# A change to a kernel

A Trainium2 kernel in Tile. Each change is traced through the code before it is run; then its result is given, and at the end why.

## The inputs

From the reference program:

~~~python
kernel_name = 'mk_perceiver_d2_seqx_r4_0c5ecc'
~~~

The reference program's inputs, by name, type and shape:

~~~text
x: float32 [16, 64, 256]
ctx_768: float32 [16, 1601, 192]
L0_xattn_wq: float32 [256, 256]
L0_xattn_bq: float32 [256]
L0_xattn_wk: float32 [192, 256]
L0_xattn_bk: float32 [256]
L0_xattn_wv: float32 [192, 256]
L0_xattn_bv: float32 [256]
L0_xattn_wo: float32 [256, 256]
L0_xattn_bo: float32 [256]
L0_attn_norm_w: float32 [256]
L0_attn_Wq: float32 [256, 1024]
L0_attn_Wkv: float32 [256, 1024]
L0_attn_Wout: float32 [512, 256]
L0_attn_q_gamma: float32 [16, 64]
L0_attn_k_gamma: float32 [8, 64]
L0_ffn_w1: float32 [256, 1024]
L0_ffn_b1: float32 [1024]
L0_ffn_w2: float32 [1024, 256]
L0_ffn_b2: float32 [256]
L1_xattn_Wq: float32 [256, 512]
L1_xattn_Wk: float32 [192, 512]
L1_xattn_Wv: float32 [192, 512]
L1_xattn_Wo: float32 [512, 256]
L1_xattn_bo: float32 [256]
L1_attn_t_k: float32 [256, 256]
L1_attn_t_v: float32 [256, 256]
L1_attn_t_q: float32 [256, 256]
L1_attn_W1: float32 [64, 256]
L1_attn_b1: float32 [64]
L1_attn_W2: float32 [256, 64]
L1_attn_b2: float32 [256]
L1_ffn_ln_gamma: float32 [256]
L1_ffn_ln_beta: float32 [256]
L1_ffn_router_w: float32 [8, 256]
L1_ffn_gate_up_w: float32 [8, 1536, 256]
L1_ffn_down_w: float32 [8, 256, 768]
L1_ffn_shared_gate_up_w: float32 [512, 256]
L1_ffn_shared_down_w: float32 [256, 256]
~~~

## The kernel

This version passes the check below. Parts that the changes do not touch are left out, as marked.

~~~python
import math
from contextlib import ExitStack
import concourse.bass as bass
import concourse.tile as tile
from concourse import mybir
from concourse._compat import with_exitstack
from concourse.bass_utils import run_bass_kernel_spmd
from concourse.masks import make_identity
F32 = mybir.dt.float32
I32 = mybir.dt.int32
BF16 = mybir.dt.bfloat16
AF = mybir.ActivationFunctionType
ALU = mybir.AluOpType
AX = mybir.AxisListType
PSUM = bass.MemoryType.PSUM
P = 128
B, N, D = 16, 64, 256
NT = B * N // P
S, DC = 1601, 192
# ... lines 20 to 22 left out
SP = NCH * P
# ... lines 24 to 27 left out
NE, FE, FS = 8, 768, 256
WE = 2 * 2 * FE + FE // P * D
CAP = B * N
SPARE = NE * CAP
BLOCKS = 15
XW = D + 2
# ... lines 34 to 40 stand in the diff
    -2.10102402082508e-06,
    -5.69250639462346e-05,
    -7.34990630326855e-04,
    -2.95459980854025e-03,
    -1.60960333262415e-02,
# ... lines 46 to 55 left out
class Perceiver:
    def __init__(self, tc, ctx, a, out):
        self.tc, self.nc, self.a, self.out = tc, tc.nc, a, out
        self.pool = ctx.enter_context(tc.tile_pool(name="resident", bufs=1))
        self.small = ctx.enter_context(tc.tile_pool(name="small", bufs=4))
        self.turn = 0
    def evacuate(self, out, in_):
        self.turn += 1
        if self.turn % 2:
            self.nc.vector.tensor_copy(out, in_)
        else:
            self.nc.scalar.copy(out, in_)
    def load(self, pool, shape, src, tag):
        t = pool.tile(shape, F32, tag=tag, name=tag)
        self.nc.sync.dma_start(t, src)
        return t
    def token_tiles(self):
        return [self.pool.tile([P, D], F32, tag=f"xn{t}", name=f"xn{t}") for t in range(NT)]
    def transposed_tiles(self):
        return [
            self.pool.tile([P, 2, 512], F32, tag=f"xt{h}", name=f"xt{h}") for h in range(2)
        ]
    def inverse_root(self, out, in_):
        self.nc.scalar.activation(in_, in_, AF.Sqrt)
        self.nc.vector.reciprocal(out, in_)
    def layernorm(self, src, out):
        nc = self.nc
        mv = self.small.tile([P, NT, 2], F32, tag="mv", name="mv", bufs=2)
        for t in range(NT):
            st = self.small.tile([P, 6], F32, tag="st", name="st")
            nc.vector.bn_stats(st, src[t])
            nc.vector.bn_aggr(mv[:, t, :], st)
        var = self.small.tile([P, NT], F32, tag="var", name="var", bufs=2)
        nc.vector.tensor_scalar(var, mv[:, :, 1], LN_EPS, None, ALU.add)
        rs = self.small.tile([P, NT], F32, tag="rs", name="rs", bufs=2)
        self.inverse_root(rs, var)
        for t in range(NT):
            nc.vector.tensor_scalar(
                out[t], src[t], mv[:, t, 0:1], rs[:, t : t + 1], ALU.subtract, ALU.mult
            )
    def transpose(self, psum, src, out, scale=None, bias=None):
        nc = self.nc
        for h in range(2):
            for c in range(2):
                ps = psum.tile([P, 512], F32, tag="tr", name="tr")
                for i in range(4):
                    nc.tensor.transpose(
                        ps[:, i * P : (i + 1) * P], src[4 * h + i][:, c * P : (c + 1) * P], self.ident
                    )
                to = out[h][:, c, :]
                if scale is not None and bias is not None:
                    nc.vector.tensor_scalar(
                        to, ps, scale[:, c : c + 1], bias[:, c : c + 1], ALU.mult, ALU.add
                    )
                elif scale is not None:
                    nc.vector.tensor_scalar(to, ps, scale[:, c : c + 1], None, ALU.mult)
                elif bias is not None:
                    nc.vector.tensor_scalar(to, ps, bias[:, c : c + 1], None, ALU.add)
                else:
                    self.evacuate(to, ps)
    def add_rows(self, row):
        for t in range(NT):
            self.nc.gpsimd.tensor_tensor(self.x[t], self.x[t], self.rows[:, row, :], ALU.add)
    def accumulate(self, ps, pairs):
        n = len(pairs)
        for i, (lhsT, rhs) in enumerate(pairs):
            self.nc.tensor.matmul(ps, lhsT, rhs, start=i == 0, stop=i == n - 1)
    def start(self):
        nc, a, pool = self.nc, self.a, self.pool
        self.x = []
        for t in range(NT):
            xt = pool.tile([P, D], F32, tag=f"x{t}", name=f"x{t}")
            nc.sync.dma_start(xt, a["x"][t * P : (t + 1) * P, :])
            self.x.append(xt)
        self.cols = self.load(pool, [P, C_END], a["cols"], "cols")
        self.ident = pool.tile([P, P], F32, tag="ident", name="ident")
        make_identity(nc, self.ident)
        self.rows = pool.tile([P, 3, D], F32, tag="rows", name="rows")
# ... lines 134 to 141 left out
        self.wo = self.load(pool, [P, 2, D], a["x0_wo"].rearrange("(k p) n -> p k n", p=P), "wd")
    def cross0(self):
        nc, tc, a = self.nc, self.tc, self.a
        units = 2 * B
        with ExitStack() as ctx:
            sb = ctx.enter_context(tc.tile_pool(name="c0", bufs=2))
            one = ctx.enter_context(tc.tile_pool(name="c0q", bufs=1))
            ps_s = ctx.enter_context(tc.tile_pool(name="c0s", bufs=1, space=PSUM))
# ... lines 150 to 153 left out
            mask = one.tile([P, 2], F32, tag="mask", name="mask")
# ... lines 155 to 177 left out
                    ps = ps_p.tile([P, 512], F32, tag="tr", name="kv")
# ... lines 179 to 203 left out
                made = [ps_p.tile([P, 512], F32, tag="tr", name="kv") for _ in parts]
# ... lines 205 to 227 left out
                made = [ps_p.tile([P, 4, P], F32, tag="tr", name="kv") for _ in groups]
# ... lines 229 to 255 left out
            def scores(u, pp, n, later):
                lo, hi = SCORES[n]
                s = ps_s.tile([P, 2, 512], F32, tag="s", name="s")
                for i in range(2):
                    r = slice(32 * (2 * pp + i), 32 * (2 * pp + i) + 32)
                    nc.tensor.matmul(
                        s[:, i, : hi - lo],
                        q[u % 2][r, u // 2, :],
                        kts[u % 3][r, lo:hi],
                        start=True,
                        stop=True,
                    )
                later()
                if n == 0:
                    mxs[u, pp] = self.small.tile([P, 2, 4], F32, tag="mx", name="mx")
                nc.vector.tensor_reduce(
                    mxs[u, pp][:, :, n : n + 1], s[:, :, : hi - lo], AX.X, ALU.max
                )
            def maxima(u, pp):
                nm = self.small.tile([P, 2], F32, tag="nm", name="nm")
                nc.vector.tensor_reduce(nm, mxs.pop((u, pp)), AX.X, ALU.max, negate=True)
                to = parts[pp][:, 2 * pp : 2 * pp + 2, :]
# ... lines 278 to 289 left out
            def weights_fill(u, pp, n):
                lo, hi = CHUNKS[n]
                w = ps_s.tile([P, 2, 4, P], F32, tag="w", name="w")
                rows = [slice(32 * j, 32 * j + 32) for j in (2 * pp, 2 * pp + 1)]
# ... lines 294 to 314 left out
            def weights_exp(u, pp, n, w):
                lo, hi = CHUNKS[n]
                if (u, n) not in pts:
                    pts[u, n] = sb.tile([P, 4, 4, P], F32, tag="pt", name="pt", bufs=3)
                nc.scalar.activation(
                    pts[u, n][:, 2 * pp : 2 * pp + 2, : hi - lo, :], w[:, :, : hi - lo, :], AF.Exp
                )
            def weigh(u, n):
                if n == 0:
                    os[u] = ps_s.tile([P, P], F32, tag="o", name="o")
                lo, hi = CHUNKS[n]
                pt, vt = pts.pop((u, n)), vts[u % 2]
                for k in range(lo, hi):
                    w = chunk_rows(k)
                    for e in range(2):
                        for j in range(4):
                            nc.tensor.matmul(
                                os[u][32 * j : 32 * j + 32, e * N : (e + 1) * N],
                                vt[:w, k, 2 * j + e, :],
                                pt[:w, j, k - lo, e * N : (e + 1) * N],
# ... lines 335 to 338 left out
                if n == 3:
                    sums[u] = sb.tile([P, P], F32, tag="os", name="os")
                    nc.scalar.copy(sums[u], os.pop(u))
            def finish(u):
                b, c = u // 2, u % 2
                ps = ps_s.tile([P, 4, 32], F32, tag="x", name="x")
                nc.tensor.transpose(ps.rearrange("p j d -> p (j d)"), sums.pop(u), self.ident)
                den = self.small.tile([P, 4], F32, tag="den", name="den")
                nc.vector.reciprocal(den, ps[:, :, 16])
                to = att[b // 2][N * (b % 2) : N * (b % 2) + N, c * P : (c + 1) * P]
                to = to.rearrange("p (j e d) -> p j e d", j=4, e=2)
                for e in range(2):
                    r = slice(N * e, N * e + N)
                    nc.vector.tensor_tensor(
                        to[:, :, e, :],
                        ps[r, :, :16],
# ... lines 355 to 360 stand in the diff
            with tc.manual_schedule():
                load(0)
                load(1)
                for t in range(-4, 8 * units + 13):
                    made = []
                    def fill(t=t, made=made):
                        if d := due(t, 10):
                            u, m = d
                            made.append((u, (m + 1) % 2, m // 2))
                            made.append(weights_fill(*made[0]))
                    if d := due(t, 0):
                        scores(d[0], d[1] % 2, d[1] // 2, fill)
                    else:
                        fill()
                    if made:
                        weights_exp(*made[0], made[1])
# ... lines 377 to 382 left out
                            maxima(d[0], pp)
                        if (d := due(t, 8 + pp)) and d[1] == 0:
                            maxima_by_row(d[0], pp)
                    if (d := due(t, 20)) and d[1] == 0:
# ... lines 387 to 401 stand in the diff
        self.skv = self.load(
# ... lines 403 to 598 stand in the diff
        self.yk = self.load(pool, [P, 4, D], a["x1_wkt"].rearrange("(k p) n -> p k n", p=P), "wb")
        self.yv = self.load(
            pool, [DH, 2, 512], a["x1_wv"].rearrange("(k p) n -> p k n", p=DH), "wc"
        )
        self.yo = self.load(pool, [P, 4, D], a["x1_wo"].rearrange("(k p) n -> p k n", p=P), "wd")
    def cross1(self, ps_m, scan, early):
        nc, tc, a = self.nc, self.tc, self.a
        units = 4 * B
        with ExitStack() as ctx:
            sb = ctx.enter_context(tc.tile_pool(name="c1", bufs=2))
            one = ctx.enter_context(tc.tile_pool(name="c1q", bufs=1))
            ps_s = ctx.enter_context(tc.tile_pool(name="c1s", bufs=2, space=PSUM))
            ps_w = ctx.enter_context(tc.tile_pool(name="c1w", bufs=2, space=PSUM))
# ... lines 612 to 621 stand in the diff
                rest = sb.tile([P, SA], F32, tag="ctr", name="ctr")
                nc.sync.dma_start(main, a["ctx_m"][b, :, :S])
                nc.sync.dma_start(rest, a["ctx_r"][b])
                cts[b] = main, rest
                full = (NCH - 1) * P
                nc.sync.dma_start(
                    cns[b % 2][:, : NCH - 1, :DC],
                    a["ctx"][b, :full, :].rearrange("(k p) d -> p k d", p=P),
                )
                nc.sync.dma_start(cns[b % 2][: S - full, NCH - 1, :DC], a["ctx"][b, full:, :])
            def queries(t):
                tok = slice((t % 4) * P, (t % 4 + 1) * P)
                m = ps_m.tile([P, 4, P], F32, tag="tr", name="m")
                for c in range(4):
                    self.accumulate(
                        m[:, c, :],
                        [
                            (self.yq[:, k, c * P : (c + 1) * P], xt[t // 4][:, k, tok])
# ... lines 640 to 642 left out
                qts[t] = sb.tile([P, 4, P], F32, tag="qt", name="qt")
                self.evacuate(qts[t], m)
            def queries_by_width(t, h):
                if h == 0:
                    qws[t] = sb.tile([P, 2, 2, 8, N], F32, tag="qw", name="qw")
                r = slice((h % 2) * 64, (h % 2) * 64 + 64)
                m = ps_m.tile([P, 2, P], F32, tag="tr", name="m")
                for i in range(2):
                    nc.tensor.matmul(
                        m[:, i, :],
                        self.yk[r, h // 2, i * P : (i + 1) * P],
                        qts[t][r, h // 2, :],
# ... lines 655 to 668 left out
            def scores_main(v):
                ss[v] = [ps_s.tile([P, 2, 512], F32, tag="s", name=f"s{n}") for n in range(2)]
# ... lines 671 to 678 left out
            def scores_rest(v):
                for n, (lo, hi) in enumerate(PARTS):
                    r = slice((n % 2) * 64, (n % 2) * 64 + 64)
                    at = 0 if n < 2 else 401
# ... lines 683 to 689 left out
            def weights(v):
                s0, s1 = ss.pop(v)
                mx = self.small.tile([P, 2], F32, tag="mx", name="mx")
# ... lines 693 to 702 left out
            def transposed(v, n):
                if n == 0:
                    pts[v] = sb.tile([P, NCH, P], F32, tag="pt", name="pt")
# ... lines 706 to 712 left out
                copy = nc.scalar.copy if n % 2 else nc.vector.tensor_copy
                copy(pts[v][:w, ks[0] : ks[-1] + 1, :], t[:w, : len(ks), :])
            def weigh(v):
                pt, cn = pts.pop(v), cns[v // 4 % 2]
# ... lines 717 to 724 left out
                den = self.small.tile([P, 1], F32, tag="den1", name="den1")
# ... lines 726 to 728 left out
            def sums_by_width(v):
                b, j = divmod(v, 4)
                if v % 8 == 0:
                    uts[b // 2] = sb.tile([DH, 2, 8, 2, N], F32, tag="ut", name="ut")
                m = ps_m.tile([DH, 2, P], F32, tag="tr", name="m")
                for i in range(2):
                    nc.tensor.transpose(m[:, i, :], us[v][:, i * DH : (i + 1) * DH], self.ident)
                for i in range(2):
                    self.evacuate(
                        uts[b // 2][:, i, 2 * j : 2 * j + 2, b % 2, :],
                        m[:, i, :].rearrange("p (e q) -> p e q", e=2),
                    )
            def values(t):
                m = ps_m.tile([P, 4, P], F32, tag="tr", name="m")
# ... lines 743 to 753 left out
                ats[t] = sb.tile([P, 4, P], F32, tag="at", name="at")
                self.evacuate(ats[t], m)
            def output(t):
                m = ps_m.tile([P, D], F32, tag="tr", name="m")
                self.accumulate(m, [(ats[t][:, k, :], self.yo[:, k, :]) for k in range(4)])
                nc.vector.tensor_tensor(self.x[t], m, self.x[t], ALU.add)
                scan.ready = t + 1
# ... lines 761 to 826 left out
        def psum(name):
            return ps_m.tile([P, 512], F32, tag="tr", name=name)
# ... lines 829 to 831 left out
            var = self.small.tile([P, 1], F32, tag="var1", name="var1")
            nc.vector.tensor_scalar(var, mv[:, 1:2], LN_EPS, None, ALU.add)
            xs = sb.tile([P, D], F32, tag="xs", name="xs")
# ... lines 835 to 978 left out
        xt = self.xt
        before = one.tile([P, P], F32, tag="before", name="before")
# ... lines 981 to 991 left out
        def psum(name):
            return ps_m.tile([P, 512], F32, tag="tr", name=name)
# ... lines 994 to 996 left out
            var = self.small.tile([P, 1], F32, tag="var1", name="var1")
# ... lines 998 to 1023 left out
            at = sb.tile([P, NE], F32, tag="at", name="at")
# ... lines 1025 to 1042 left out
    def moments(self, t):
        st = self.small.tile([P, 6], F32, tag="st", name="st")
        self.nc.vector.bn_stats(st, self.x[t])
        mv = self.small.tile([P, 2], F32, tag="mv1", name="mv1")
        self.nc.vector.bn_aggr(mv, st)
        return mv
    def normalized(self, to, t, mv, var):
        rs = self.small.tile([P, 1], F32, tag="rs1", name="rs1")
        self.inverse_root(rs, var)
        for xs in to:
            self.nc.vector.tensor_scalar(xs, self.x[t], mv[:, 0:1], rs, ALU.subtract, ALU.mult)
    def counted(self, pool, name, pattern, by, base=0):
        shape = [P] + [n for _, n in pattern]
        i = pool.tile(shape, I32, tag=f"{name}i", name=f"{name}i")
        self.nc.gpsimd.iota(i, pattern, base=base, channel_multiplier=by)
# ... lines 1058 to 1072 left out
        x, x2, p, q = (sb.tile([P, N], F32, tag=f"erf{n}", name=f"erf{n}")[r] for n in range(4))
# ... lines 1074 to 1101 left out
        def tile_of(name, shape, dtype=F32):
            return one.tile(shape, dtype, tag=name, name=name)
        shape = [P, NE, NE - 1]
        steps = self.counted(one, "steps", [[P, NE - 1]], 0, P)
        more = tile_of("more", shape)
# ... lines 1107 to 1120 left out
        shape = [P, BLOCKS, NE]
# ... lines 1122 to 1129 left out
        e, at = tile_of("blocke", [P, BLOCKS]), tile_of("blockat", [P, BLOCKS])
# ... lines 1131 to 1138 left out
        both = tile_of("blocks", [P, 2, BLOCKS], I32)
# ... lines 1140 to 1142 left out
    def experts(self, shared, rows, scan):
        nc, tc, xt, a = self.nc, self.tc, self.xt, self.a
        with ExitStack() as ctx:
            sb = ctx.enter_context(tc.tile_pool(name="mo", bufs=2))
            weights = ctx.enter_context(tc.tile_pool(name="wm", bufs=4))
            one = ctx.enter_context(tc.tile_pool(name="mo1", bufs=1))
# ... lines 1149 to 1157 left out
                hid = sb.tile([P, 2, 512], F32, tag="hids", name="hids")[:, :, :n]
# ... lines 1159 to 1182 left out
                xs[j] = sb.tile([P, XW], F32, tag="xs", name="xs", bufs=4)
                nc.sync.dma_start(xs[j], src)
            def turn(j):
                m = ps_m.tile([P, 512], F32, tag="tr", name="xst")
# ... lines 1187 to 1192 left out
            def hidden(j):
                gu = ws[j][:, : 4 * FE].rearrange("p (k n) -> p k n", k=2)
                hids[j] = sb.tile([P, 6, P], F32, tag="hid", name="hid")
                for i in range(3):
                    ps = ps_g.tile([P, 4, P], F32, tag="g", name="g")
                    for n in range(4):
                        lo = (n // 2) * FE + (2 * i + n % 2) * P
                        self.accumulate(
                            ps[:, n, :],
                            [(gu[:, k, lo : lo + P], xst[j][:, k, :]) for k in range(2)],
                        )
                    sg = sb.tile([P, 2, P], F32, tag="sg", name="sg")
                    nc.scalar.activation(sg, ps[:, :2, :], AF.Silu)
                    nc.vector.tensor_tensor(hids[j][:, 2 * i : 2 * i + 2, :], ps[:, 2:, :], sg, ALU.mult)
            def output(j):
                dn = ws[j][:, 4 * FE :].rearrange("p (k n) -> p k n", n=D)
                ps = ps_y.tile([P, D], F32, tag="y", name="y")
                self.accumulate(ps, [(hids[j][:, k, :], dn[:, k, :]) for k in range(6)])
                y = sb.tile([P, D], F32, tag="ys", name="ys")
                nc.vector.tensor_scalar(y, ps, xs[j][:, D + 1 :], None, ALU.mult)
                to = sb.tile([P, 1], I32, tag="to", name="to")
                nc.vector.tensor_copy(to, xs[j][:, D : D + 1])
                nc.gpsimd.indirect_dma_start(
                    self.out, bass.IndirectOffsetOnAxis(to, 0), y, None, compute_op=ALU.add
                )
            def load(j, table):
# ... lines 1219 to 1221 left out
                elif j < NE + BLOCKS:
                    n = j - NE
                    at = nc.sync.value_load(table[0:1, 0, n : n + 1], min_val=0, max_val=SPARE)
# ... lines 1225 to 1248 left out
    def gates(self, sb, logits, to):
# ... lines 1250 to 1263 left out
        less, den, gap, e2, g1 = (narrow(n) for n in ("less", "dene", "gap", "e2", "g1"))
# ... lines 1265 to 1267 left out
        nc.scalar.activation(probs, logits, AF.Exp, bias=less)
        top2, hot2 = largest(2, others)
        both = wide("both")
        nc.vector.tensor_tensor(both, hot1, hot2, ALU.add)
        nc.vector.tensor_reduce(den, probs, AX.X, ALU.add)
        nc.scalar.activation(gap, top2, AF.Exp, bias=less)
        nc.vector.reciprocal(den, den)
        nc.vector.scalar_tensor_tensor(gap, gap, -1.0, den, ALU.add, ALU.mult)
        nc.scalar.activation(e2, gap, AF.Exp)
        nc.vector.tensor_scalar(g1, e2, 1.0, None, ALU.add)
        nc.vector.reciprocal(to[0], g1)
        nc.vector.tensor_tensor(to[1], e2, to[0], ALU.mult)
        return (hot1, hot2), both
class Beside:
    def __init__(self, net, steps, inputs):
        self.net, self.ready = net, 0
        net.stepped = net.turned = 0
# ... lines 1285 to 1287 left out
    def go_on(self, long=False, behind=2):
        there = self.ready, self.net.stepped
# ... lines 1290 to 1304 left out
    def turn(self, tiles):
        while self.net.turned < tiles:
# ... lines 1307 to 1311 left out
def perceiver_kernel(ctx: ExitStack, tc: tile.TileContext, a: dict, out: bass.AP):
    net = Perceiver(tc, ctx, a, out)
    net.start()
    net.load_cross0()
    dram = ctx.enter_context(tc.tile_pool(name="rows", bufs=1, space=bass.MemoryType.DRAM))
    rows = dram.tile([SPARE + P, XW], F32, tag="rows", name="rows")
    with tc.tile_pool(name="w0", bufs=1) as weights:
# ... lines 1319 to 1326 stand in the diff
    net.load_steps(one)
# ... lines 1328 to 1334 stand in the diff
def layout(i):
    import numpy as np
    def columns(name):
        return i[name].reshape(-1, P).T
    def expert(gu, dn):
        parts = [
            w.transpose(0, 2, 1).reshape(len(w), -1, P, w.shape[1]).transpose(0, 2, 1, 3)
            for w in (gu, dn)
        ]
        return np.concatenate([w.reshape(len(w), P, -1) for w in parts], axis=2)
    cols = [
        columns(n)
        for n in (
            "L0_xattn_bq",
            "L0_xattn_bk",
            "L0_xattn_bv",
            "L0_attn_norm_w",
            "L0_ffn_b1",
            "L1_ffn_ln_gamma",
# ... lines 1354 to 1359 stand in the diff
        for m in range(2)
    ]
    arrays = {
        "x": i["x"].reshape(B * N, D),
        "ctx": i["ctx_768"],
        "ctx_m": ctx_t[:, :P, :SP],
        "ctx_h": np.concatenate([ctx_t[:, P:, :HALF], ctx_t[:, P:, HALF:]], axis=1),
        "ctx_r": np.concatenate(rest, axis=1),
        "cols": np.concatenate(cols, axis=1),
        "rows": np.concatenate([i["L0_xattn_bo"], i["L0_ffn_b2"], i["L1_xattn_bo"]]),
        "x0_wq": i["L0_xattn_wq"],
# ... lines 1371 to 1380 stand in the diff
        "x1_wkt": np.concatenate([i["L1_xattn_Wk"].T, i["L1_xattn_Wk"].T[:, P:]], axis=1),
        "x1_wv": i["L1_xattn_Wv"],
        "x1_wo": i["L1_xattn_Wo"],
        "t_kt": i["L1_attn_t_k"].T,
        "t_vt": i["L1_attn_t_v"].T,
# ... lines 1386 to 1388 left out
        "t_w2t": np.concatenate([i["L1_attn_W2"].T, i["L1_attn_b2"][None]]),
# ... lines 1390 to 1394 left out
    return {k: np.ascontiguousarray(v) for k, v in arrays.items()}
def kernel(**inputs):
    import concourse.bacc as bacc
    import numpy as np
    nc = bacc.Bacc("TRN2", target_bir_lowering=False, num_devices=1)
    arrays = layout({k: np.asarray(v) for k, v in inputs.items()})
    a = {
        k: nc.dram_tensor(f"in_{k}", v.shape, mybir.dt.from_np(v.dtype), kind="ExternalInput").ap()
# ... lines 1403 to 1408 left out
    return r.results[0]["out"][: B * N].reshape(B, N, D)
~~~

## The check

Each version is built for the chip and then run in the instruction-level simulator with its race detector on. The run must end, and the outputs must be finite and agree with the reference within bounds. A version can fail by a data race, a semaphore race, a deadlock, NaN or inf, wrong values, a read of memory that it has not written, or a refusal by the build. The simulator fills memory that was never written with NaN and refuses most reads of bytes that still belong to an earlier tile. Tile gives a tile its slot at its first write; tiles of one tag take their slots in the order in which the code first writes them, while other ready work may be reordered; a deadlock over slots is found when the kernel is built.

## Change 1, to the kernel above

~~~diff
--- before.py
+++ after.py
@@ -34,7 +34,7 @@
 LN_EPS = 1e-5
 RMS_EPS = 2.0**-23
 F32_MAX = 3.4028234663852886e38
-C_BQ, C_BK, C_BV, C_NORM, C_B1, C_GAMMA, C_BETA, C_END = 0, 2, 4, 6, 8, 16, 18, 20
+C_BQ, C_BK, C_BV, C_NORM, C_B1, C_GAMMA, C_BETA, C_GQ, C_GK, C_END = 0, 2, 4, 6, 8, 16, 18, 20, 28, 32
 ERF_P = [
     -2.72614225801306e-10,
     2.77068142495902e-08,
@@ -355,6 +355,19 @@
                         den[r, :].unsqueeze(2).to_broadcast([N, 4, 16]),
                         ALU.mult,
                     )
+            ats = {}
+            def sums_by_width(t):
+                ps = ps_p.tile([P, 2, P], F32, tag="tr", name="kv")
+                for c in range(2):
+                    nc.tensor.transpose(ps[:, c, :], att[t][:, c * P : (c + 1) * P], self.ident)
+                ats[t] = sb.tile([P, 2, P], F32, tag="at", name="at", bufs=1)
+                for c in range(2):
+                    bias = self.cols[:, C_BV + c : C_BV + c + 1]
+                    nc.vector.tensor_scalar(ats[t][:, c, :], ps[:, c, :], bias, None, ALU.add)
+            def output(t):
+                ps = ps_p.tile([P, D], F32, tag="tr", name="kv")
+                self.accumulate(ps, [(ats[t][:, k, :], self.wo[:, k, :]) for k in range(2)])
+                nc.vector.tensor_tensor(self.x[t], ps, self.x[t], ALU.add)
             def due(t, first, period=1):
                 u, m = divmod(t - first, 8)
                 return (u, m) if 0 <= u < units and m % period == 0 else None
@@ -387,15 +400,15 @@
                         finish(d[0])
                     if d := due(t, 13, 2):
                         weigh(d[0], d[1] // 2)
+                    n, m = divmod(t - 45, 32)
+                    if 0 <= n and m == 0:
+                        sums_by_width(n)
+                    if 0 <= n and m == 2:
+                        output(n)
                     if t % 16 == 4 and 20 <= t < 16 * B - 12:
                         load(t // 16 + 1)
-            at = self.transposed_tiles()
-            self.transpose(ps_p, att, at, bias=self.cols[:, C_BV : C_BV + 2])
-            for t in range(NT):
-                ps = ps_p.tile([P, D], F32, tag="tr", name="tr")
-                cols = slice((t % 4) * P, (t % 4 + 1) * P)
-                self.accumulate(ps, [(at[t // 4][:, k, cols], self.wo[:, k, :]) for k in range(2)])
-                nc.vector.tensor_tensor(self.x[t], ps, self.x[t], ALU.add)
+                sums_by_width(NT - 1)
+                output(NT - 1)
     def load_self(self, pool):
         nc, a = self.nc, self.a
         self.sq = self.load(pool, [P, 2, 1024], a["s_wq"].rearrange("(k p) n -> p k n", p=P), "sq")
@@ -403,196 +416,264 @@
             pool, [P, 2, 1024], a["s_wkv"].rearrange("(k p) n -> p k n", p=P), "skv"
         )
         self.so = self.load(pool, [P, 4, D], a["s_wo"].rearrange("(k p) n -> p k n", p=P), "so")
-        self.gam = pool.tile([P, 1536], F32, tag="gam", name="gam")
-        nc.gpsimd.dma_start(self.gam, a["gam"].partition_broadcast(P))
-        nc.vector.tensor_scalar(self.gam, self.gam, 1.0, 8.0, ALU.add, ALU.mult)
         self.f1 = self.load(pool, [P, 2, 1024], a["f_w1"].rearrange("(k p) n -> p k n", p=P), "f1")
         self.f2 = self.load(pool, [P, 8, D], a["f_w2"].rearrange("(k p) n -> p k n", p=P), "f2")
-    def self_attention(self):
+    def middle(self):
         nc, tc = self.nc, self.tc
+        H = 8
         with ExitStack() as ctx:
             sb = ctx.enter_context(tc.tile_pool(name="sa", bufs=2))
             one = ctx.enter_context(tc.tile_pool(name="sa1", bufs=1))
+            ps_q = ctx.enter_context(tc.tile_pool(name="saq", bufs=3, space=PSUM))
+            ps_y = ctx.enter_context(tc.tile_pool(name="say", bufs=1, space=PSUM))
+            ps_m = ctx.enter_context(tc.tile_pool(name="sam", bufs=4, space=PSUM))
             mask = one.tile([P, N], F32, tag="mask", name="mask")
-            nc.gpsimd.memset(mask, 0.0)
-            stack = one.tile([P, N], F32, tag="stack", name="stack")
-            nc.vector.tensor_tensor(stack, self.ident[:, :N], self.ident[:, N:], ALU.add)
-            for g in range(2):
-                r = slice(g * N, g * N + N)
+            nc.gpsimd.memset(mask, 1.0)
+            for b in range(2):
+                r = slice(b * N, b * N + N)
                 nc.gpsimd.affine_select(
                     out=mask[r, :],
                     in_=mask[r, :],
-                    pattern=[[-1, N]],
+                    pattern=[[1, N]],
                     compare_op=ALU.is_ge,
-                    fill=-F32_MAX,
+                    fill=0.0,
                     base=0,
-                    channel_multiplier=1,
-                )
-            xn, xt = self.token_tiles(), self.transposed_tiles()
-            self.layernorm(self.x, xn)
-            ms = self.small.tile([P, NT], F32, tag="ms", name="ms", bufs=1)
-            for t in range(NT):
-                junk = sb.tile([P, D], F32, tag="junk", name="junk")
-                nc.scalar.activation(junk, xn[t], AF.Square, accum_out=ms[:, t : t + 1])
-            nc.vector.tensor_scalar(ms, ms, 1.0 / D, RMS_EPS, ALU.mult, ALU.add)
-            rr = self.small.tile([P, NT], F32, tag="rr", name="rr", bufs=1)
-            self.inverse_root(rr, ms)
-            for t in range(NT):
-                nc.vector.tensor_scalar(xn[t], xn[t], rr[:, t : t + 1], None, ALU.mult)
-            qk = [one.tile([P, 24, 64], F32, tag=f"qk{t}", name=f"qk{t}") for t in range(NT)]
-            v = [one.tile([P, 512], F32, tag=f"v{t}", name=f"v{t}") for t in range(NT)]
-            ssq = one.tile([P, NT, 24], F32, tag="ssq", name="ssq")
-            with tc.tile_pool(name="sap", bufs=4, space=PSUM) as ps_a, tc.tile_pool(
-                name="sat", bufs=2, space=PSUM
-            ) as ps_t:
-                self.transpose(ps_t, xn, xt, scale=self.cols[:, C_NORM : C_NORM + 2])
-                for t in range(NT):
-                    tok = slice((t % 4) * P, (t % 4 + 1) * P)
-                    flat = qk[t].rearrange("p h d -> p (h d)")
-                    for w, lo, to in (
-                        (self.sq, 0, flat[:, 0:512]),
-                        (self.sq, 512, flat[:, 512:1024]),
-                        (self.skv, 0, flat[:, 1024:1536]),
-                        (self.skv, 512, v[t]),
-                    ):
-                        ps = ps_a.tile([P, 512], F32, tag="a", name="a")
-                        self.accumulate(
-                            ps, [(xt[t // 4][:, k, tok], w[:, k, lo : lo + 512]) for k in range(2)]
-                        )
-                        self.evacuate(to, ps)
-                    sq = sb.tile([P, 24, 64], F32, tag="sqr", name="sqr")
-                    nc.gpsimd.tensor_tensor(sq, qk[t], qk[t], ALU.mult)
-                    nc.vector.tensor_reduce(ssq[:, t, :], sq, AX.X, ALU.add)
-            rn = one.tile([P, NT, 24], F32, tag="rn", name="rn")
-            nc.scalar.activation(ssq, ssq, AF.Sqrt)
-            nc.vector.tensor_scalar(ssq, ssq, 1e-12, None, ALU.max)
-            nc.vector.reciprocal(rn, ssq)
-            with tc.tile_pool(name="sb2", bufs=2, space=PSUM) as ps_t, tc.tile_pool(
-                name="sb1", bufs=1, space=PSUM
-            ) as ps_1:
-                def probabilities(t):
-                    nc.vector.tensor_tensor(
-                        qk[t], qk[t], rn[:, t, :].unsqueeze(2).to_broadcast([P, 24, 64]), ALU.mult
-                    )
-                    nc.gpsimd.tensor_tensor(
-                        qk[t], qk[t], self.gam.rearrange("p (h d) -> p h d", d=64), ALU.mult
-                    )
-                    qt = sb.tile([64, 8, 2, 2, N], F32, tag="qt", name="qt")
-                    kt = sb.tile([64, 8, 2, N], F32, tag="kt", name="kt")
-                    for hh in range(0, 8, 2):
-                        ps = ps_t.tile([64, 2, 2, 2, N], F32, tag="tr", name="tr")
-                        for h in range(2):
-                            for g in range(2):
-                                nc.tensor.transpose(
-                                    ps[:, h, :, g, :], qk[t][:, (hh + h) * 2 + g, :], self.ident
-                                )
-                        self.evacuate(
-                            qt[:, hh : hh + 2].rearrange("p h b g i -> p (h b g i)"),
-                            ps.rearrange("p h b g i -> p (h b g i)"),
-                        )
-                    for hh in range(0, 8, 4):
-                        ps = ps_t.tile([64, 4, P], F32, tag="tr", name="tr")
-                        for h in range(4):
-                            nc.tensor.transpose(ps[:, h, :], qk[t][:, 16 + hh + h, :], self.ident)
-                        self.evacuate(
-                            kt[:, hh : hh + 4].rearrange("p h b j -> p (h b j)"),
-                            ps.rearrange("p h q -> p (h q)"),
-                        )
-                    s = ps_1.tile([P, 16, N], F32, tag="s", name="s")
-                    for h in range(8):
+                    channel_multiplier=-1,
+                )
+            stack = one.tile([P, N], F32, tag="stack", name="stack")
+            nc.vector.tensor_tensor(stack, self.ident[:, :N], self.ident[:, N:], ALU.add)
+            gam, gk = (one.tile([P, n], F32, tag=f"gam{n}", name=f"gam{n}") for n in (8, 4))
+            nc.vector.tensor_scalar(gam, self.cols[:, C_GQ:C_GK], 1.0, 8.0, ALU.add, ALU.mult)
+            nc.vector.tensor_scalar(gk, self.cols[:, C_GK:C_END], 1.0, 8.0, ALU.add, ALU.mult)
+            by_pair = gam.rearrange("p (m g) -> p m g", g=2)
+            nc.vector.tensor_tensor(
+                by_pair, by_pair, gk.unsqueeze(2).to_broadcast([P, 4, 2]), ALU.mult
+            )
+            for w in (self.sq, self.skv):
+                for k in range(2):
+                    norm = self.cols[:, C_NORM + k : C_NORM + k + 1]
+                    nc.gpsimd.tensor_scalar(w[:, k, :], w[:, k, :], norm, None, ALU.mult)
+            vs = [one.tile([P, H, 65], F32, tag=f"v{i}", name=f"v{i}") for i in range(2)]
+            for t in vs:
+                nc.gpsimd.memset(t[:, :, 64:], 1.0)
+            def psum(name):
+                return ps_m.tile([P, 512], F32, tag="m", name=name)
+            def norm(t, n, scale, bias):
+                mv = self.moments(t)
+                var = self.small.tile([P, 1], F32, tag="var1", name="var1")
+                nc.vector.tensor_scalar(var, mv[:, 1:2], scale, bias, ALU.mult, ALU.add)
+                xs = sb.tile([P, D], F32, tag=f"xs{n}", name=f"xs{n}")
+                self.normalized([xs], t, mv, var)
+                return xs
+            def by_width(xs, to, copy):
+                m = psum("t")
+                for c in range(2):
+                    nc.tensor.transpose(
+                        m[:, c * P : (c + 1) * P], xs[:, c * P : (c + 1) * P], self.ident
+                    )
+                copy(to, m[:, : 2 * P].rearrange("p (c n) -> p c n", c=2))
+            def add_row(t, row):
+                nc.gpsimd.tensor_tensor(self.x[t], self.x[t], self.rows[:, row, :], ALU.add)
+            x1, x2, x3, xts, xt2s, made, ssqs, qks, qts, kts, ps, os, ats, hids, ys = (
+                {} for _ in range(15)
+            )
+            def norm1(t):
+                x1[t] = norm(t, 1, 1.0 + RMS_EPS, RMS_EPS * LN_EPS)
+            def turn1(t):
+                xts[t] = sb.tile([P, 2, P], F32, tag="xt1", name="xt1")
+                by_width(x1.pop(t), xts[t], nc.scalar.copy)
+            def project(t, n):
+                w, lo = (self.sq, 512 * n) if n < 2 else (self.skv, 512 * (n - 2))
+                m = (ps_m if n == 3 else ps_q).tile(
+                    [P, 512], F32, tag="m" if n == 3 else "q", name="a"
+                )
+                self.accumulate(m, [(xts[t][:, k, :], w[:, k, lo : lo + 512]) for k in range(2)])
+                if n == 3:
+                    nc.scalar.copy(vs[t % 2][:, :, :64], m.rearrange("p (h d) -> p h d", d=64))
+                    return
+                made[t, n] = m
+                sq = sb.tile([P, 8, 64], F32, tag="sqr", name="sqr")
+                nc.scalar.activation(sq, m.rearrange("p (h d) -> p h d", d=64), AF.Square)
+                if t not in ssqs:
+                    ssqs[t] = self.small.tile([P, 24], F32, tag="ssq", name="ssq", bufs=2)
+                nc.vector.tensor_reduce(ssqs[t][:, 8 * n : 8 * n + 8], sq, AX.X, ALU.add)
+            def inverse_norms(t):
+                nc.scalar.activation(ssqs[t], ssqs[t], AF.Sqrt)
+                nc.vector.tensor_scalar(ssqs[t], ssqs[t], 1e-12, None, ALU.max)
+                nc.vector.reciprocal(ssqs[t], ssqs[t])
+                qks[t] = sb.tile([P, 3, 8, 64], F32, tag="qk", name="qk")
+            def over_norm(t, n):
+                nc.vector.tensor_tensor(
+                    qks[t][:, n],
+                    made.pop((t, n)).rearrange("p (h d) -> p h d", d=64),
+                    ssqs[t][:, 8 * n : 8 * n + 8].unsqueeze(2).to_broadcast([P, 8, 64]),
+                    ALU.mult,
+                )
+            def turn_keys(t):
+                m = psum("t")
+                for i in range(4):
+                    nc.tensor.transpose(
+                        m[:, i * P : (i + 1) * P], qks[t][:, 2, 2 * i : 2 * i + 2, :], self.ident
+                    )
+                kts[t] = sb.tile([P, 4, P], F32, tag="kt", name="kt")
+                nc.scalar.copy(kts[t], m.rearrange("p (m n) -> p m n", m=4))
+            def turn_queries(t, n):
+                if n == 0:
+                    qts[t] = sb.tile([P, 8, P], F32, tag="qt", name="qt")
+                m = psum("t")
+                for i in range(4):
+                    nc.tensor.transpose(
+                        m[:, i * P : (i + 1) * P], qks[t][:, n, 2 * i : 2 * i + 2, :], self.ident
+                    )
+                nc.vector.tensor_tensor(
+                    qts[t][:, 4 * n : 4 * n + 4, :],
+                    m.rearrange("p (m n) -> p m n", m=4),
+                    gam[:, 4 * n : 4 * n + 4].unsqueeze(2).to_broadcast([P, 4, P]),
+                    ALU.mult,
+                )
+            def scores(t):
+                ss = [psum(f"s{e}").rearrange("p (m n) -> p m n", m=4) for e in range(2)]
+                q, k = qts.pop(t), kts.pop(t)
+                for m in range(4):
+                    for e in range(2):
+                        r = slice(e * 64, e * 64 + 64)
                         for b in range(2):
+                            c = slice(b * N, b * N + N)
                             nc.tensor.matmul(
-                                s[:, 2 * h + b, :],
-                                qt[:, h, b].rearrange("p g i -> p (g i)"),
-                                kt[:, h, b],
+                                ss[e][c, m, :].rearrange("p (g i) -> p g i", g=2),
+                                k[r, m, c],
+                                q[r, 2 * m : 2 * m + 2, c],
                                 start=True,
                                 stop=True,
                             )
-                    p = sb.tile([P, 16, N], F32, tag="p", name="p")
-                    nc.scalar.activation(p, s, AF.Tanh, scale=1.0 / 50.0)
-                    nc.vector.scalar_tensor_tensor(
-                        p,
-                        p,
-                        50.0 / 8.0,
-                        mask.unsqueeze(1).to_broadcast([P, 16, N]),
+                p = ps[t] = sb.tile([P, 2, 4, 2 * N], F32, tag="p", name="p")
+                for e in range(2):
+                    nc.scalar.activation(p[:, e], ss[e], AF.Tanh, scale=1.0 / 50.0)
+                    nc.scalar.activation(p[:, e], p[:, e], AF.Exp, scale=50.0 / 8.0)
+                    of = p[:, e].rearrange("p m (g i) -> p (m g) i", g=2)
+                    nc.gpsimd.tensor_tensor(
+                        of, of, mask.unsqueeze(1).to_broadcast([P, 8, N]), ALU.mult
+                    )
+            def attend(t):
+                made = [psum(f"o{i}") for i in range(4)]
+                p, v = ps.pop(t), vs[t % 2]
+                for h in range(H):
+                    for b in range(2):
+                        r, at = slice(b * N, b * N + N), h % 4 * 65
+                        nc.tensor.matmul(
+                            made[2 * (h // 4) + b][:, at : at + 65],
+                            p[r, h % 2, h // 2, :],
+                            v[r, h, :],
+                            start=True,
+                            stop=True,
+                        )
+                o = os[t] = sb.tile([P, 2, H, 64], F32, tag="o", name="o")
+                for i, m in enumerate(made):
+                    m = m[:, : 4 * 65].rearrange("p (h d) -> p h d", d=65)
+                    den = self.small.tile([P, 4], F32, tag="den", name="den")
+                    nc.vector.reciprocal(den, m[:, :, 64])
+                    nc.vector.tensor_tensor(
+                        o[:, i % 2, i // 2 * 4 : i // 2 * 4 + 4, :],
+                        m[:, :, :64],
+                        den.unsqueeze(2).to_broadcast([P, 4, 64]),
                         ALU.mult,
-                        ALU.add,
-                    )
-                    mx = self.small.tile([P, 16], F32, tag="mx16", name="mx16")
-                    nc.vector.tensor_reduce(mx, p, AX.X, ALU.max)
-                    nc.gpsimd.tensor_tensor(
-                        p, p, mx.unsqueeze(2).to_broadcast([P, 16, N]), ALU.subtract
-                    )
-                    nc.scalar.activation(p, p, AF.Exp)
-                    return p
-                def attend(t, p):
-                    den = self.small.tile([P, 16], F32, tag="den16", name="den16")
-                    nc.vector.tensor_reduce(den, p, AX.X, ALU.add)
-                    nc.vector.reciprocal(den, den)
-                    nc.gpsimd.tensor_tensor(
-                        p, p, den.unsqueeze(2).to_broadcast([P, 16, N]), ALU.mult
-                    )
-                    ps = ps_t.tile([P, 8, N], F32, tag="tr", name="tr")
-                    for h in range(8):
+                    )
+            def join(t):
+                m = psum("j").rearrange("p (m b n) -> p m b n", m=4, b=2)
+                o = os.pop(t)
+                for i in range(4):
+                    for b in range(2):
                         nc.tensor.matmul(
-                            ps[:, h, :],
-                            p[:, 2 * h : 2 * h + 2, :].rearrange("p b j -> p (b j)"),
+                            m[:, i, b, :],
+                            o[:, b, 2 * i : 2 * i + 2, :].rearrange("p h d -> p (h d)"),
                             stack,
                             start=True,
                             stop=True,
                         )
-                    pt = sb.tile([P, 8, N], F32, tag="pt", name="pt")
-                    self.evacuate(pt, ps)
-                    at = sb.tile([P, 4, P], F32, tag="at", name="at")
-                    for b in range(2):
-                        rows = slice(b * N, b * N + N)
-                        o = ps_1.tile([P, 4, N], F32, tag=f"o{b}", name=f"o{b}")
-                        for h in range(8):
-                            nc.tensor.matmul(
-                                o[(h % 2) * 64 : (h % 2) * 64 + 64, h // 2, :],
-                                v[t][rows, h * 64 : (h + 1) * 64],
-                                pt[rows, h, :],
-                                start=True,
-                                stop=True,
-                            )
-                        self.evacuate(at[:, :, rows], o)
-                    ps = ps_1.tile([P, D], F32, tag="y", name="y")
-                    self.accumulate(ps, [(at[:, k, :], self.so[:, k, :]) for k in range(4)])
-                    nc.vector.tensor_tensor(self.x[t], ps, self.x[t], ALU.add)
-                pending = None
-                for t in range(NT):
-                    p = probabilities(t)
-                    if pending is not None:
-                        attend(*pending)
-                    pending = (t, p)
-                attend(*pending)
-    def feed_forward(self):
-        nc, tc = self.nc, self.tc
-        with tc.tile_pool(name="ff", bufs=2) as sb, tc.tile_pool(
-            name="ffp", bufs=2, space=PSUM
-        ) as ps_2, tc.tile_pool(name="ffh", bufs=3, space=PSUM) as ps_h:
-            xn, xt = self.token_tiles(), self.transposed_tiles()
-            self.layernorm(self.x, xn)
-            self.add_rows(1)
-            self.transpose(ps_2, xn, xt)
-            for h in range(2):
-                hid = sb.tile([P, 8, 512], F32, tag="hid", name="hid")
-                for f in range(8):
-                    ps = ps_h.tile([P, 512], F32, tag="h", name="h")
+                ats[t] = sb.tile([P, 4, P], F32, tag="at", name="at")
+                nc.scalar.copy(ats[t], m.rearrange("p m b n -> p m (b n)"))
+            def attention_out(t):
+                m = psum("y")[:, :D]
+                at = ats.pop(t)
+                self.accumulate(m, [(at[:, k, :], self.so[:, k, :]) for k in range(4)])
+                nc.vector.tensor_tensor(self.x[t], m, self.x[t], ALU.add)
+            def norm2(t):
+                x2[t] = norm(t, 2, 1.0, LN_EPS)
+                add_row(t, 1)
+            def turn2(t):
+                xt2s[t] = sb.tile([P, 2, P], F32, tag="xt2", name="xt2")
+                by_width(x2.pop(t), xt2s[t], nc.scalar.copy)
+            def hidden(t, n):
+                if n == 0:
+                    hids[t] = sb.tile([P, 8, P], F32, tag="hid", name="hid")
+                m = psum("h").rearrange("p (f n) -> p f n", f=4)
+                for i in range(4):
+                    f = 4 * n + i
                     self.accumulate(
-                        ps, [(self.f1[:, k, f * P : (f + 1) * P], xt[h][:, k, :]) for k in range(2)]
-                    )
+                        m[:, i, :],
+                        [(self.f1[:, k, f * P : (f + 1) * P], xt2s[t][:, k, :]) for k in range(2)],
+                    )
+                for i in range(4):
+                    f = 4 * n + i
                     nc.scalar.activation(
-                        hid[:, f, :], ps, AF.Gelu, bias=self.cols[:, C_B1 + f : C_B1 + f + 1]
-                    )
-                for i in range(4):
-                    t = 4 * h + i
-                    ps = ps_2.tile([P, D], F32, tag="y", name="y")
-                    self.accumulate(
-                        ps,
-                        [(hid[:, f, i * P : (i + 1) * P], self.f2[:, f, :]) for f in range(8)],
-                    )
-                    nc.vector.tensor_tensor(self.x[t], ps, self.x[t], ALU.add)
+                        hids[t][:, f, :],
+                        m[:, i, :],
+                        AF.Gelu,
+                        bias=self.cols[:, C_B1 + f : C_B1 + f + 1],
+                    )
+            def feed_out(t, n):
+                if n == 0:
+                    ys[t] = ps_y.tile([P, D], F32, tag="y", name="y")
+                for f in range(4 * n, 4 * n + 4):
+                    nc.tensor.matmul(
+                        ys[t], hids[t][:, f, :], self.f2[:, f, :], start=f == 0, stop=f == 7
+                    )
+                if n == 1:
+                    nc.vector.tensor_tensor(self.x[t], ys.pop(t), self.x[t], ALU.add)
+            def norm3(t):
+                x3[t] = norm(t, 3, 1.0, LN_EPS)
+                add_row(t, 2)
+            def turn3(t):
+                tok = slice(t % 4 * P, (t % 4 + 1) * P)
+                by_width(x3.pop(t), self.xt[t // 4][:, :, tok], nc.vector.tensor_copy)
+            def each(*pieces):
+                for f, t, *more in pieces:
+                    if 0 <= t < NT:
+                        f(t, *more)
+            with tc.manual_schedule():
+                for t in range(-1, NT + 2):
+                    before, after = t - 1, t + 1
+                    each(
+                        (turn_keys, t),
+                        (turn_queries, t, 0),
+                        (turn2, before),
+                        (turn_queries, t, 1),
+                    )
+                    if t < 0:
+                        norm1(after)
+                    each(
+                        (hidden, before, 0),
+                        (hidden, before, 1),
+                        (turn1, after),
+                        (scores, t),
+                        (turn3, before - 1),
+                        (feed_out, before, 0),
+                        (project, after, 2),
+                        (attend, t),
+                        (project, after, 0),
+                        (join, t),
+                        (project, after, 1),
+                        (inverse_norms, after),
+                        (over_norm, after, 2),
+                        (over_norm, after, 0),
+                        (attention_out, t),
+                        (over_norm, after, 1),
+                        (norm2, t),
+                        (project, after, 3),
+                        (feed_out, before, 1),
+                        (norm3, before),
+                        (norm1, after + 1),
+                    )
     def load_cross1(self):
         a, pool = self.a, self.pool
         self.yq = self.load(pool, [P, 2, 512], a["x1_wq"].rearrange("(k p) n -> p k n", p=P), "wa")
@@ -612,10 +693,7 @@
             cns = [one.tile([P, NCH, DC + 1], F32, tag=f"cn{i}", name=f"cn{i}") for i in range(2)]
             for t in cns:
                 nc.gpsimd.memset(t[:, :, DC:], 1.0)
-            xn, xt = self.token_tiles(), self.xt
-            self.layernorm(self.x, xn)
-            self.add_rows(2)
-            self.transpose(ps_m, xn, xt)
+            xt = self.xt
             cts, qts, qws, ss, ps, pts, us, uss, uts, ats = ({} for _ in range(10))
             def load(b):
                 main = sb.tile([P, S], F32, tag="ctm", name="ctm")
@@ -1319,8 +1397,8 @@
         net.load_self(weights)
         net.cross0()
         net.load_cross1()
-        net.self_attention()
-        net.feed_forward()
+        net.xt = net.transposed_tiles()
+        net.middle()
     one = ctx.enter_context(tc.tile_pool(name="st1", bufs=1))
     sb = ctx.enter_context(tc.tile_pool(name="st", bufs=2))
     ps_m = ctx.enter_context(tc.tile_pool(name="tr", bufs=2, space=PSUM))
@@ -1328,7 +1406,6 @@
     router = net.load(one, [P, 2, 8], a["m_rw"].rearrange("(k p) n -> p k n", p=P), "rw")
     net.ps_m = ps_m
     shared = net.load(one, [P, 6 * FS], a["m_sw"], "sw")
-    net.xt = net.transposed_tiles()
     scan = Beside(net, net.steps(one, sb, ps_m), net.inputs(one, sb, ps_m, router, rows))
     net.cross1(ps_m, scan, lambda: net.mark_rows(one, rows))
     net.experts(shared, rows, scan)
@@ -1354,6 +1431,8 @@
             "L1_ffn_ln_beta",
         )
     ]
+    cols.append(i["L0_attn_q_gamma"].reshape(4, 2, 2, 64).transpose(1, 3, 0, 2).reshape(P, 8))
+    cols.append(i["L0_attn_k_gamma"].reshape(4, 2, 64).transpose(1, 2, 0).reshape(P, 4))
     ctx_t = np.pad(i["ctx_768"].transpose(0, 2, 1), ((0, 0), (0, 0), (0, 2 * HALF - S)))
     rest = [
         np.concatenate([ctx_t[:, P:, slice(*PARTS[n])] for n in (m, m + 2)], axis=2)
@@ -1371,10 +1450,9 @@
         "x0_wk": np.concatenate([i["L0_xattn_wk"], i["L0_xattn_wk"][P:]]),
         "x0_wv": np.concatenate([i["L0_xattn_wv"], i["L0_xattn_wv"][P:]]),
         "x0_wo": i["L0_xattn_wo"],
-        "s_wq": i["L0_attn_Wq"],
+        "s_wq": i["L0_attn_Wq"].reshape(D, 4, 2, 2, 64).transpose(0, 1, 3, 2, 4).reshape(D, 1024),
         "s_wkv": i["L0_attn_Wkv"],
         "s_wo": i["L0_attn_Wout"],
-        "gam": np.concatenate([i["L0_attn_q_gamma"].ravel(), i["L0_attn_k_gamma"].ravel()]),
         "f_w1": i["L0_ffn_w1"],
         "f_w2": i["L0_ffn_w2"],
         "x1_wq": i["L1_xattn_Wq"],
~~~

### Trace

1. Hunks in order.
 - Constants: `C_GQ=20`, `C_GK=28`, `C_END=32`.
 - `cross0`: new `sums_by_width` and `output` (PSUM tag `tr` of `ps_p`, SBUF tag `at`, bufs=1), called in the loop. The final transpose pass goes.
 - `load_self`: the `gam` tile and its DMA go.
 - `self_attention` and `feed_forward` become `middle`, pipelined over tiles, with PSUM pools of 3, 1 and 4 banks and new SBUF tags.
 - `cross1`: its layernorm, row addition and transpose go, and `self.xt` is read.
 - Top level: `net.xt` is made before `middle`.
 - `layout`: two gamma blocks join `cols`, `s_wq` is permuted, `gam` goes.

2. Does `sums_by_width(n)` run before `att[n]` is complete? `att[b // 2]` with `b = u // 2` collects units 4n..4n+3. The last weigh of unit u comes at t = 13+8u+6 = 19+8u. The printed condition before the left-out lines is `due(t, 20)` with `d[1] == 0`, which appears to guard `finish`. For u=3 that is t=44, and `sums_by_width(0)` comes at 45, `output(0)` at 47. A middle tile n=3 gives finish at 140, then 141 and 143. The loop's last t is 268, where unit 31 finishes. n=7 would need 269, so the two calls after the loop, still under `manual_schedule`, serve tile 7 exactly once. The bias `C_BV + c` sits on transposed partitions, as the old bias did. `at` with one slot holds tile n only until `output(n)`.

3. Space. `middle` per partition, doubled tags: xs1..3 6 KiB, xt1 and xt2 4, sqr 4, qk 12, kt 4, qt 8, p 8, o 8, at 4, hid 8, together 66 KiB. Single ones are about 5 KiB. The removed `qk{t}` and `v{t}` alone took 48+16 KiB, and `gam` 6 KiB more. PSUM is 3+1+4 = 8 banks, each tile at most 2 KiB, which is exactly what the Trainium skill gives per partition. `cross0`'s pools are closed, and the `tr` pool opens after `middle` returns.

4. Layout. `s_wq` goes from (m,e,g,d) to (m,g,e,d), head h=2m+e. `project(t,n)` takes 8 blocks. `turn_queries` pair i at n is index 4n+i = 2m+g, with partitions e*64+d. The q gamma `transpose(1, 3, 0, 2)` gives rows (e,d), columns (m,g): it matches. The k gamma gives columns m, and `gk.unsqueeze(2)` spreads it over g. Product (gq+1)*8*(gk+1)*8 on q alone equals the old product in q·k. The columns are appended after beta, so they land at 20..27 and 28..31.

5. Is the fused norm equal? LN then RMS gives (x-m)/sqrt(v + R(v+e)), that is (1+R)v + R·e. `norm(t, 1, 1.0 + RMS_EPS, RMS_EPS * LN_EPS)` is that. The norm weight moves to the input rows of `sq` and `skv`, one column per k, and GpSimd touches only SBUF there.

6. Scores, first trip: m=0, e=0, b=0: `k[0:64,0,0:64]` against `q[0:64,0:2,0:64]` into partitions 0..63 of `ss[0]`; b=1 into 64..127. e=1 uses rows 64..127 and writes `ss[1]`. Do different row tiles meet in one bank? The Trainium skill's PSUM page warns that this raises a collision. Here the row tile is e and so is the bank. In `attend` the row tile is b and the bank is `made[2 * (h // 4) + b]`, so b again picks the bank. `join` uses all 128 rows. Closed by those indices.

7. Mask and softmax. Scores now have keys on partitions, so causality is i >= j. `pattern=[[1, N]]`, `channel_multiplier=-1` keeps i-j >= 0 and fills 0 elsewhere. Without the maximum, Exp sees at most 6.25 in magnitude, so no overflow. The diagonal is kept, so the denominator is positive. The ones column `t[:, :, 64:]` is set in both `vs` tiles, and `project(.,3)` writes only `:64`. Columns used reach 4*65=260. `o[(g i), b, h, d]` is divided per g before `stack` adds the two groups, as before.

8. Accumulation bits. Groups in a shared bank are single matmuls or are completed one after another: `hidden` finishes each pair for i before the next i. `feed_out` stays open across other work (n=0, later n=1), but its bank in `ps_y` has no other group. No `first_mm` clears a live partial sum.

9. Slots over the trips.
 - t=-1: `norm1(0)`, `turn1(0)`, projects 2,0,1 take the three `q` banks, the three `over_norm` calls free them, project 3, `norm1(1)`.
 - t=3: keys/queries of 3; hidden of 2, then `scores(3)`, `turn3(1)`; `attend(3)` needs four `m` banks, whose earlier readers all precede it in code. Project 3 of tile 4 writes `vs[0]`, not the `vs[1]` of tile 3.
 - t=8: hidden, `feed_out` and `norm3` of 7; t=9: `turn3(7)`.
 `qk`, `ssq`, `kt`, `qt`, `hid` each have at most two live tiles, and no first write waits on a reader placed after it.

10. `self.xt` and rows. `norm2` reads x after `attention_out`, then adds row 1. `norm3` follows `feed_out(.,1)` and then adds row 2: the old order. `turn3` fills both `self.xt` tiles, 4 tokens blocks of 128 each, before `cross1` takes them. They are the same tile objects, since the later `transposed_tiles()` call is removed.

11. Is a three-dimensional input legal in `nc.tensor.transpose(..., qks[t][:, 2, 2 * i : 2 * i + 2, :], self.ident)`? The two inner dims hold 128 contiguous elements, so the access encodes as a plain row of 128. The removed code gave transpose an output of [64,2,N] for a 128-wide identity, so shapes are not compared dim by dim there on the output side. Whether the builder compares the input's dims is not shown; this remains the one open point. The DVE multiplies read at most one PSUM operand each, the other being SBUF, which the skill's PSUM page permits.

12. Left-out lines cannot be checked for another use of `C_END`; the printed use is only the load of `cols`, whose width becomes 32 on both sides.

13. Weighing: no ordering, slot, bank or value fault follows from the printed lines. The riskiest new access is the row-tiled writing in `scores` and `attend`, closed by `ss[e]` and by `2 * (h // 4) + b`. The remaining doubt is a builder refusal of the 3-D transpose input. The forecast is that the version passes.

Verdict before the run: it passes the check (chance of passing: 83 in 100).

### Result

The version passed the check. It also gave the right result on a Trainium2 chip.

## Why change 1 passed

A near version failed with a data race:

~~~text
PsumBankConflict: PSUM bank conflict (core 0): PE WRITE(o2_10359) and the earlier PE WRITE(o2_10359) both use PSUM bank 6, partitions 0-31, and nothing orders them: the earlier instruction is PE instruction #7888 and engine PE is only synchronized with PE instructions through #7872. PSUM collision: two Tensor Engine matmuls from different row tiles (stationary operands at SBUF partitions 0 and 64, tiling mode 64x128) write the same PSUM bank quadrant (partitions 0-127 and 0-127) without ordering. The PE array runs different row tiles of one tiling mode concurrently; on trn2 this is NRT error 1004 (PSUM_COLLISION) at 4 or more fp32 columns per matmul and silently wrong sums at 1-2 columns.
[cut]
~~~

From that version to this one (the hunks that bear on the fault; 2 others are left out):

~~~diff
--- before.py
+++ after.py
@@ -555,14 +556,11 @@
                     )
             def attend(t):
-                made = [psum(f"o{i}") for i in range(3)]
+                made = [psum(f"o{i}") for i in range(4)]
                 p, v = ps.pop(t), vs[t % 2]
-                for i in range(H + 1):
-                    for b, h in ((0, i), (1, i - 1)):
-                        if not 0 <= h < H:
-                            continue
-                        r = slice(b * N, b * N + N)
-                        ps_o, at = (made[b], h) if h < H - 1 else (made[2], b)
+                for h in range(H):
+                    for b in range(2):
+                        r, at = slice(b * N, b * N + N), h % 4 * 65
                         nc.tensor.matmul(
-                            ps_o[:, at * 65 : (at + 1) * 65],
+                            made[2 * (h // 4) + b][:, at : at + 65],
                             p[r, h % 2, h // 2, :],
                             v[r, h, :],
@@ -571,11 +569,13 @@
                         )
                 o = os[t] = sb.tile([P, 2, H, 64], F32, tag="o", name="o")
-                for m, to in zip(made, (o[:, 0, : H - 1, :], o[:, 1, : H - 1, :], o[:, :, H - 1, :])):
-                    n = to.shape[1]
-                    m = m[:, : n * 65].rearrange("p (h d) -> p h d", d=65)
-                    den = self.small.tile([P, n], F32, tag=f"den{n}", name="den")
+                for i, m in enumerate(made):
+                    m = m[:, : 4 * 65].rearrange("p (h d) -> p h d", d=65)
+                    den = self.small.tile([P, 4], F32, tag="den", name="den")
                     nc.vector.reciprocal(den, m[:, :, 64])
                     nc.vector.tensor_tensor(
-                        to, m[:, :, :64], den.unsqueeze(2).to_broadcast([P, n, 64]), ALU.mult
+                        o[:, i % 2, i // 2 * 4 : i // 2 * 4 + 4, :],
+                        m[:, :, :64],
+                        den.unsqueeze(2).to_broadcast([P, 4, 64]),
+                        ALU.mult,
                     )
             def join(t):
~~~

The easiest place to break is the packing of `attend`'s outputs. Each matmul takes only 64 contraction rows, `r = slice(b * N, b * N + N)`, so b selects the row tile, at partition 0 or 64. Matmuls of different row tiles may run concurrently, and the Trainium skill's PSUM page says two such writes into one bank and quadrant collide.

The near version used three tiles. With `(made[b], h) if h < H - 1 else (made[2], b)`, head 7 of both batch halves wrote `made[2]`, named `o2`: first b=0, then, after one matmul into `made[1]`, b=1. The message names `o2`, stationary operands at partitions 0 and 64, and mode 64x128. These are the only two writes to that tile. Disjoint columns 0..64 and 65..129 do not help, because the rule goes by bank and quadrant.

Here `made[2 * (h // 4) + b]` gives each bank a single b, so the 16 matmuls fall into four banks of four writes each, two banks written from partition 0 and two from partition 64, with heads at columns up to 260 of 512. `scores` keeps the same rule, with row tile e writing only `ss[e]`. The rule stands on the skill page and in the message. This version also passed on the chip; the near version on a chip was not run.

The trace in hindsight. Step 6 decided it: it asked whether different row tiles meet in one bank and closed that with `ss[e]` and `made[2 * (h // 4) + b]`, the very line the near version lacked. One false detail is in step 2, "The printed condition before the left-out lines": line 386 ends the printed `due(t, 20)` condition and the diff hunk begins at 387 with `finish(d[0])`, so nothing is left out between them and the guard is certain, not apparent. Step 12 is also wrong that the load of `cols` is the only printed use of `C_END`: the diff uses it again in `self.cols[:, C_GK:C_END]`, where 28..31 gives the four columns that `gk` needs. The times 44, 140 and 268 stand, as do the 66 KiB sum and the 8 banks. The pass settles step 11's doubt about the 3-D transpose input and step 12's about `C_END`.

To carry over. When matmuls that contract over only part of the partitions are packed into shared PSUM tiles, list for each bank the start partition of every stationary operand writing it. Two different row tiles of one tiling mode in one bank and quadrant with nothing ordering them collide, even at disjoint columns.
